# A change to a kernel

A Trainium2 kernel in raw Bass. Each change is traced through the code before it is run; then its result is given, and at the end why.

## The inputs

From the reference program:

~~~python
kernel_name = 'mk_lm_tower_d1_tok_ids768_r4_c7bfab'
~~~

The reference program's inputs, by name, type and shape:

~~~text
x: int32 [32, 128]
mask_BS_i1_0: int32 [32, 128]
pos_BS: int32 [32, 128]
L0_tok_word_emb: float32 [30522, 192]
L0_tok_pos_emb: float32 [128, 192]
L0_tok_type_emb: float32 [2, 192]
L0_tok_gamma: float32 [192]
L0_tok_beta: float32 [192]
L0_attn_Wk: float32 [192, 192]
L0_attn_Wq: float32 [192, 192]
L0_attn_Wv: float32 [192, 192]
L0_ffn_router_w: float32 [8, 192]
L0_ffn_w1: float32 [8, 512, 192]
L0_ffn_w2: float32 [8, 192, 512]
~~~

## The kernel

This version passes the check below. Parts that the changes do not touch are left out, as marked.

~~~python
import concourse.bass as bass
from concourse import mybir
from contextlib import ExitStack
def tower_kernel(nc, ids, pt_rows, word_emb, pos_emb, type_emb, gamma, beta,
                 wq, wk, wv_t, router_t, w1_t, w2_t, out):
    fp32, fp16, bf16, i32, u32 = (mybir.dt.float32, mybir.dt.float16, mybir.dt.bfloat16,
                                  mybir.dt.int32, mybir.dt.uint32)
    ALU = mybir.AluOpType
    ACT = mybir.ActivationFunctionType
    AX = mybir.AxisListType.X
    P = 128
    D = word_emb.shape[1]
    D2 = D - P
    TILES = ids.shape[1]
# ... lines 15 to 18 left out
    TOP = 2
    CH = 4
    CHUNKS = TILES // CH
    PAIRS = TILES // 2
# ... lines 23 to 25 left out
    SLOTS = (TOP * TOKENS + E * (P - 1)) // P
# ... lines 27 to 29 left out
    TRASH = PADS * TOP * P
    LEAD = 2
    ctx = ExitStack()
    with ctx:
# ... lines 34 to 38 left out
        y_rows = nc.dram_tensor("y_rows", (TOP * TOKENS + TRASH, D), fp32, kind="Internal").ap()
# ... lines 40 to 53 left out
        before = sb("before", [P, P], bf16)
        ones_b = sb("ones_b", [P, P], bf16)
        mean_w = sb("mean_w", [P, P])
        ones_f = sb("ones_f", [P, P])
        part = sb("part", [P, 2])
        part_i = sb("part_i", [P, 2], i32)
# ... lines 60 to 64 left out
        ids_sb = sb("ids_sb", [P, TILES], i32)
# ... lines 66 to 69 left out
        pt_ids = [sb(f"pt_ids{n}", [P, 2, CH * P], i32) for n in range(2)]
# ... lines 71 to 104 left out
        x2 = sb("x2", [P, CH, D])
        rows = [sb(f"rows{n}", [P, CH, ROW], fp16) for n in range(4)]
        x2T = sb("x2T", [P, CH, 3, P], fp16)
        rt_f = sb("rt_f", [P, 2, E])
        rt = sb("rt", [P, 4, E], fp16)
# ... lines 110 to 115 left out
        idxf = sb("idxf", [P, CH, TOP])
        picked = sb("picked", [P, TOP, TILES, E])
        top_p = sb("top_p", [P, TOP, TILES])
        marks = sb("marks", [P, CH + 1, E], bf16)
        place = sb("place", [P, CH, E])
        place_k = sb("place_k", [P, TOP, CH, E])
        slot_f = sb("slot_f", [P, TOP, CH])
        slot = [sb(f"slot{n}", [P, TOP, CH], i32) for n in range(2)]
# ... lines 124 to 126 left out
        sqs = sb("sqs", [P, 7])
        scale_i = sb("scale_i", [P, 4, 2], i32)
        scale = sb("scale", [P, 8])
        cnt = sb("cnt", [P, E])
        cnt_i = sb("cnt_i", [P, E], i32)
# ... lines 132 to 136 left out
        e_i = sb("e_i", [P, SLOTS], i32)
        row_i = sb("row_i", [P, SLOTS], i32)
        base_i = sb("base_i", [P, E], i32)
# ... lines 140 to 144 left out
        y_sb = [carve((D,)) for n in range(4)]
        y_to = [sb(f"y_to{n}", [P, 1], i32) for n in range(4)]
        imp = sb("imp", [P, E])
        bal = sb("bal", [P, TOP, TILES, E])
        wgt = sb("wgt", [P, TOP, TILES])
        wsum = sb("wsum", [P, TILES])
        junk = [bal[:].rearrange("p k t e -> p (k t e)").bitcast(bf16)[:, n * I:(n + 1) * I] for n in range(2)]
        word_f = word[:].rearrange("p t d -> p (t d)")
        n_pads = PADS * ROW // 2
        pads = word_f[:, 0:n_pads].rearrange("p (n r) -> p n r", n=PADS)
        passed = word_f[:, n_pads:n_pads + SLOTS * E].rearrange("p (t e) -> p t e", e=E)
        BACK = 2
# ... lines 157 to 168 stand in the diff
        s_w1in, s_w2in, s_rin = sem("w1_in"), sem("w2_in"), sem("router_in")
        s_word = [sem(f"words_in{n}") for n in range(2)]
        s_pt = [sem(f"pt_ids_in{n}") for n in range(2)]
        s_const = sem("const_ready")
        s_vc, s_ac, s_gc = sem("vector_step"), sem("squares_done"), sem("gpsimd_step")
        s_ac2 = sem("scalar_step")
        s_alone = sem("waits_alone")
        s_tab = sem("tables_ready")
        s_wqk, s_wqk_sb = sem("wqk_done"), sem("wqk_ready")
        s_oh, s_emb, s_embadd = sem("onehot_ready"), sem("emb_done"), sem("emb_added")
        s_wv, s_hv, s_coef = sem("word_variances_ready"), sem("h_variances_ready"), sem("coefs_ready")
        s_wg, s_hg, s_bg = sem("word_guesses_ready"), sem("h_guesses_ready"), sem("batch_guesses_ready")
        s_rowvar, s_bv = sem("rowvar_ready"), sem("batch_var_done")
        s_r2v, s_r2 = sem("second_variances_ready"), sem("second_guesses_ready")
        s_r2c, s_x2 = sem("second_coefs_ready"), sem("x2_ready")
# ... lines 184 to 189 left out
        s_lgx, s_ex, s_mk, s_rk = sem("logits_shifted"), sem("exp_ready"), sem("marks_ready"), sem("ranks_done")
        s_slot = sem("slots_ready")
        s_scat = [sem(f"scattered{n}") for n in range(4)]
        s_sq, s_sqs, s_scale = sem("squares_ready"), sem("squares_summed"), sem("scale_ready")
        s_whi, s_wlo = sem("w_high_ready"), sem("w_low_ready")
# ... lines 195 to 204 left out
        class Steps:
            def __init__(self, eng, s):
                self.eng, self.s, self.n = eng, s, 0
            def did(self, ins):
                self.n += 1
                ins.then_inc(self.s, 1)
                return self.n
            def wait(self, link=None):
                self.eng.wait_ge(self.s, self.n if link is None else link)
        def alone(eng):
            eng.sem_inc(s_alone, 1)
        def need(eng, s, n):
            if n > 0:
                eng.wait_ge(s, n)
        def mm(out_, lhsT, rhs, start, stop):
            return nc.tensor.matmul(out_, lhsT, rhs, start=start, stop=stop)
# ... lines 221 to 230 left out
        def _(sp):
# ... lines 232 to 236 left out
            def chunk_ids(k):
                need(sp, s_oh, k - 1)
# ... lines 239 to 246 left out
            sp.dma_start(rt_f[:, 0, :], router_t[0:P, :]).then_inc(s_rin, 16)
            sp.dma_start(rt_f[0:D2, 1, :], router_t[P:D, :]).then_inc(s_rin, 16)
            sp.dma_start(rt_f[D2:P, 1, :], router_t[P:D, :]).then_inc(s_rin, 16)
# ... lines 250 to 253 left out
            for k in range(2, CHUNKS):
                chunk_ids(k)
            sp.wait_ge(s_wlo, 2)
# ... lines 257 to 267 left out
            for n in range(4):
                sp.wait_ge(s_scat[n], 16 * TOP * CH * (CHUNKS // 4))
# ... lines 270 to 278 left out
            y_v = y_rows[0:TOP * TOKENS, :].rearrange("(b p k) d -> p b (k d)", p=P, k=TOP)
            for g in range(TILES // BACK):
                need(sp, s_fin, g - backs + 1)
# ... lines 282 to 286 left out
        def _(pool):
# ... lines 288 to 297 left out
            links.did(gp.memset(ones_f[:], 1.0))
# ... lines 299 to 309 left out
            for dst, pat, mult in ((iota_e[:], [[1, E]], 0), (token2[:], [[2 * P, TILES]], 2),
                                   (base[:], [[REGION, E]], 0), (tile_no[:], [[1, SLOTS]], 0)):
                links.did(gp.iota(dst, pat, base=0, channel_multiplier=mult,
                                  allow_small_or_imprecise_dtypes=True))
            links.wait()
            gp.nop().then_inc(s_const, 1)
            pool.wait_ge(s_ids, 16)
            def words(c):
                need(pool, s_word[c % 2], 16 * CH * (c // 2))
                for t in range(c * CH, (c + 1) * CH):
                    gp.indirect_dma_start(word[:, t, :], None, word_emb,
                                          bass.IndirectOffsetOnAxis(ids_sb[:, t:t + 1], 0))\
                      .then_inc(s_word[c % 2], 16)
            words(0)
            words(1)
            for c in range(2, CHUNKS):
# ... lines 326 to 332 stand in the diff
                    links.did(gp.iota(pads[:, :, D + 1], [[TOP * P, PADS]], base=TOP * TOKENS, channel_multiplier=TOP,
                                      allow_small_or_imprecise_dtypes=True))
                    links.wait()
                    gp.nop().then_inc(s_pads, 1)
                pool.wait_ge(s_slot, r + 1)
                for k in range(TOP):
                    for t in range(CH):
                        gp.indirect_dma_start(sorted_rows, bass.IndirectOffsetOnAxis(slot[r % 2][:, k, t:t + 1], 0),
                                              rows[n][:, t, :], None).then_inc(s_scat[n], 16)
            with pool.Fori(0, SLOTS // 4) as i:
                for q in range(4):
# ... lines 344 to 348 left out
        def _(pe):
# ... lines 350 to 352 left out
            def multiply_wq_wk():
                pe.wait_ge(s_attw, 6 * 16)
                for m, (lo, n) in enumerate(((0, P), (P, D2))):
                    mm(g[0:n, m * D:(m + 1) * D], wq_sb[:, 0, lo:lo + n], wk_sb[:, 0, :], True, False)
                    last = mm(g[0:n, m * D:(m + 1) * D], wq_sb[0:D2, 1, lo:lo + n], wk_sb[0:D2, 1, :], False, True)
                last.then_inc(s_wqk, 1)
            def embed(k, q):
                if q == 0:
                    pe.wait_ge(s_oh, k + 1)
                need(pe, s_embadd, 2 * k + q)
                for u in range(2):
                    dst = emb[:, u * D:(u + 1) * D]
                    t = slice((2 * q + u) * P, (2 * q + u + 1) * P)
                    for n in range(3):
                        mm(dst, onehot[:, 0, t], tab_p[n][:, 0, :], n == 0, False)
                    last = mm(dst, onehot[:, 1, t], type_p[:], False, True)
# ... lines 369 to 375 stand in the diff
                pe.wait_ge(s_xn, j + 1)
                need(pe, s_xtsb, j)
                for u in range(2):
                    nc.tensor.transpose(xt[:, u * P:(u + 1) * P], xn[par][:, u, 0:P], ident[:])
                    last = nc.tensor.transpose(xt[0:D2, (2 + u) * P:(3 + u) * P], xn[par][:, u, P:D], ident[:])
                last.then_inc(s_xt, 1)
            def project(j):
                par = j % 2
                if j == 0:
                    pe.wait_ge(s_wqk_sb, 1)
                pe.wait_ge(s_xtsb, j + 1)
                need(pe, s_gsb, j)
                for m, (lo, n) in enumerate(((0, P), (P, D2))):
                    dst = g[0:n, m * 2 * P:(m + 1) * 2 * P]
                    mm(dst, wqk[:, 0, lo:lo + n], xnT[par][:, 0, :], True, False)
                    last = mm(dst, wqk[0:D2, 1, lo:lo + n], xnT[par][0:D2, 1, :], False, True)
                last.then_inc(s_g, 1)
                need(pe, s_vsb, j)
                for u in range(2):
                    dst = v[:, u * D:(u + 1) * D]
                    mm(dst, xnT[par][:, 0, u * P:(u + 1) * P], wv_sb[:, 0, :], True, False)
                    last = mm(dst, xnT[par][0:D2, 1, u * P:(u + 1) * P], wv_sb[0:D2, 1, :], False, True)
                last.then_inc(s_v, 1)
            def scores(j):
                par = j % 2
                pe.wait_ge(s_gsb, j + 1)
                need(pe, s_ptsb, j)
                for u in range(2):
                    dst, c = s[:, u * P:(u + 1) * P], slice(u * P, (u + 1) * P)
                    mm(dst, gT[par][:, 0, c], xnT[par][:, 0, c], True, False)
                    last = mm(dst, gT[par][0:D2, 1, c], xnT[par][0:D2, 1, c], False, True)
# ... lines 407 to 412 left out
            def attend(j):
                par = j % 2
                need(pe, s_res, j)
                if j == 0:
                    pe.wait_ge(s_sqs, 2)
                    mm(o[:, 2 * D:2 * D + 1], ones_f[:], sqs[:, 1:2], True, True)
                pe.wait_ge(s_ptsb, j + 1)
                pe.wait_ge(s_vsb, j + 1)
                for u in range(2):
                    last = mm(o[:, u * D:(u + 1) * D], prT[par][:, u, :], v_sb[par][:, u, :], True, True)
                last.then_inc(s_o, 1)
            x2t = x2t_b[:].bitcast(fp16)
            def transpose_rows(r, q):
                pe.wait_ge(s_rows, r + 1)
                need(pe, s_x2tsb, 2 * r + q)
                for u in range(2):
                    for k in range(3):
                        at = (3 * u + k) * P
                        last = nc.tensor.transpose(x2t[:, at:at + P],
                                                   rows[r % 4][:, 2 * q + u, k * P:(k + 1) * P], ident16[:])
                last.then_inc(s_x2t, 1)
            def logits(r):
                need(pe, s_slot, r)
                need(pe, s_bg, min(r + 5, CHUNKS))
                for t in range(CH):
                    pe.wait_ge(s_x2tsb, 2 * r + t // 2 + 1)
                    for k, (a, b) in enumerate(((0, 0), (1, 0), (0, 1), (2, 2), (2, 3))):
                        last = mm(small[:, t * E:(t + 1) * E], x2T[:, t, a, :], rt[:, b, :], k == 0, k == 4)
# ... lines 441 to 459 stand in the diff
                    mm(o[:, 2 * D:2 * D + 1], ones_f[:], sqs[:, 2:3], True, True).then_inc(s_sq, 1)
                if pair(j):
                    scores(j)
# ... lines 463 to 468 stand in the diff
                        project(j + 1)
                    if chunk(c - 2):
                        transpose_rows(c - 2, 0)
                    if pair(j):
                        transpose_p(j)
                    if chunk(c - 2):
                        transpose_rows(c - 2, 1)
                    if pair(j + 2):
                        transpose_xn(j + 2)
# ... lines 478 to 489 stand in the diff
                        transpose_p(j)
                    if pair(j + 2):
                        transpose_xn(j + 2)
            pe.wait_ge(s_slot, CHUNKS)
            mm(bank[7][:, 0:TILES * E], ones_f[:], probs[:].rearrange("p t e -> p (t e)"), True, True)\
                .then_inc(s_imp, 1)
            xt_b = bank[0][:].bitcast(fp16)
            h_b, ht_b, y_b = [bank[1], bank[2]], [bank[3], bank[4]], [bank[5], bank[6]]
            for x in (s_xft,):
                pe.sem_inc(x, 4)
            for x in (s_h1, s_ht, s_y):
# ... lines 501 to 507 left out
            def experts(t, q, r):
# ... lines 509 to 523 left out
                if not fixed or 1 <= t <= SLOTS:
# ... lines 525 to 527 left out
                    for k, (a, b) in enumerate(((0, 0), (1, 0), (0, 1), (2, 2), (2, 3))):
                        last = mm(h_b[(q - 1) % 2][:], xT[(q - 1) % 2][:, a, :],
# ... lines 530 to 537 left out
                if not fixed or 3 <= t:
                    e = loaded[0][4 + q - 3]
                    par = (q - 3) % 2
                    if fixed and t == 3:
                        pe.wait_ge(s_wlo, 3)
                    pe.wait_ge(s_lo, t - 3 + 1 + LEAD)
                    pe.wait_ge(s_ysb, t - 5 + 1 + LEAD)
                    for c in range(IC):
                        at = e * (IC * 2 * D) + c * 2 * D
                        mm(y_b[par][:, 0:2 * D], hT[par][:, 0, c, :], w2_f[:, bass.ds(at, 2 * D)], c == 0, False)
                        last = mm(y_b[par][:, 0:D], hT[par][:, 1, c, :], w2_f[:, bass.ds(at, D)], False, c == IC - 1)
                    last.then_inc(s_y, 1)
            pe.wait_ge(s_plan, 1)
            pe.wait_ge(s_wlo, 2)
# ... lines 552 to 554 left out
        def _(dve):
# ... lines 556 to 558 left out
            def newton(n, link, var, eps_value, done):
                y, t = root_0[:, n, :], root_t[:, n, :]
                if link == 0:
                    return did(ve.scalar_tensor_tensor(out=t, in0=y, scalar=-0.5, in1=y, op0=ALU.mult, op1=ALU.mult))
                wait(done)
                if link == 1:
                    return did(ve.scalar_tensor_tensor(out=t, in0=var, scalar=eps_value, in1=t, op0=ALU.add, op1=ALU.mult))
                return did(ve.scalar_tensor_tensor(out=root[:, n, :], in0=t, scalar=1.5, in1=y, op0=ALU.add, op1=ALU.mult))
# ... lines 567 to 569 left out
            did(ve.tensor_tensor(tab_r[:], tab[:], tab_p[0][:], ALU.subtract)); wait()
            did(ve.tensor_copy(tab_p[1][:], tab_r[:])); wait()
            did(ve.tensor_tensor(tab_r[:], tab_r[:], tab_p[1][:], ALU.subtract)); wait()
# ... lines 573 to 578 left out
            ve.nop().then_inc(s_tab, 1)
            dve.wait_ge(s_gb, 32)
            u0, sh = scale_i, 23
            sc = scale[:].bitcast(i32)
            def exponent(dst, src, mul, add):
                did(ve.tensor_scalar(dst, src, mul, add, ALU.mult, ALU.add)); wait()
                did(ve.tensor_scalar(dst, dst, sh, None, ALU.arith_shift_left)); wait()
            def exponent_of(n):
                u = u0[:, n, 0:1]
                did(ve.tensor_copy(sqs[:, 3 + n:4 + n], bank[4][:, 2 * D:2 * D + 1])); wait()
                did(ve.tensor_scalar(u, sqs[:, 3 + n:4 + n].bitcast(i32), 24, None, ALU.logical_shift_right)); wait()
                return u
            def low(dst, src, hi, by):
                return ve.scalar_tensor_tensor(out=dst, in0=src, scalar=by, in1=hi, op0=ALU.mult, op1=ALU.subtract)
            def sum_squares(n, squares, cols):
                dve.wait_ge(s_ac, squares)
                ve.reduce_sum(sqs[:, n:n + 1], sq[:, n, 0:cols], axis=AX).then_inc(s_sqs, 1)
            def w1_scales():
                u = exponent_of(1)
                exponent(sc[:, 0:1], u, -1.0, 202.0)
                exponent(sc[:, 1:2], u, 1.0, 52.0)
                exponent(sc[:, 4:5], u, -1.0, 198.0)
                exponent(sc[:, 5:6], u, 1.0, 56.0)
                ve.nop().then_inc(s_scale, 1)
            def w2_scales():
                u = exponent_of(2)
                exponent(sc[:, 2:3], u, -1.0, 202.0)
                exponent(sc[:, 3:4], u, 1.0, 52.0)
                did(ve.tensor_tensor(scale[:, 6:7], scale[:, 3:4], scale[:, 5:6], ALU.mult)); wait()
                ve.nop().then_inc(s_scale, 1)
            def keep_wqk():
# ... lines 610 to 612 left out
                ve.nop().then_inc(s_wqk_sb, 1)
            w2_s = stage[:].rearrange("p e a i -> p (e a i)")[:, 0:E * IC * D].rearrange("p (e c d) -> p e c d", e=E, c=IC)
            def weights(j, part):
                if j == 0 and part == 0:
                    sum_squares(1, 17, 16)
                if W1_HIGH < j <= W1_HIGH + 8 and part % 2 == 0:
                    if part == 0:
                        dve.wait_ge(s_whi, j - W1_HIGH)
                    n = 2 * (j - W1_HIGH - 1) + part // 2
                    e, k = n // 2, n % 2
                    done = did(low(w1[:, e, 2 * k + 1, :], stage[:, e, k, :], w1[:, e, 2 * k, :], scale[:, 0:1]))
                    if n == 15:
                        wait(done)
                        ve.nop().then_inc(s_wlo, 1)
                if j == W2_SUM - 1 and part == 3:
                    sum_squares(2, 33, 16)
# ... lines 629 to 646 stand in the diff
                did(ve.tensor_scalar(onehot[:, 0, :], pt_ids[k % 2][:, 0, :], part[:, 0:1], None, ALU.is_equal))
                ve.tensor_scalar(onehot[:, 1, :], pt_ids[k % 2][:, 1, :], part[:, 1:2], None, ALU.is_equal)\
                    .then_inc(s_oh, 1)
            def add_words(k, q):
                t = CH * k + 2 * q
                dve.wait_ge(s_word[k % 2], 16 * CH * (k // 2 + 1))
                dve.wait_ge(s_emb, 2 * k + q + 1)
                ve.tensor_tensor(word[:, t:t + 2, :], word[:, t:t + 2, :],
                                 bank[5][:, 0:2 * D].rearrange("p (u d) -> p u d", u=2), ALU.add).then_inc(s_embadd, 1)
                return 2 * k + q + 1
            def word_stats(k, q, added):
                dve.wait_ge(s_embadd, added)
# ... lines 659 to 661 left out
            def aggregate(mv, st, done, ready):
                wait(done)
# ... lines 664 to 666 left out
                ve.nop().then_inc(ready, 1)
            def gamma_root(k, link, done=None):
                if link == 0:
                    dve.wait_ge(s_wg, k + 1)
                return newton(0, link, mv_w[:, :, 1], 1e-12, done)
            def gamma_part(k, u):
                for t in (2 * u, 2 * u + 1):
                    last = did(ve.scalar_tensor_tensor(out=word[:, CH * k + t, :], in0=word[:, CH * k + t, :],
                                                       scalar=mv_w[:, t, 0:1], in1=gb[:, 0, :],
                                                       op0=ALU.subtract, op1=ALU.mult))
                return last
            def beta_part(k, u, done):
                wait(done)
                for t in (2 * u, 2 * u + 1):
                    last = did(ve.scalar_tensor_tensor(out=h[:, CH * k + t, :], in0=word[:, CH * k + t, :],
                                                       scalar=root[:, 0, t:t + 1], in1=gb[:, 1, :],
                                                       op0=ALU.mult, op1=ALU.add))
                return last
            def h_stats(k, u, done):
                wait(done)
# ... lines 687 to 689 left out
            def row_variance(k, link, done=None):
                if link == 0:
                    dve.wait_ge(s_hv, k + 1)
                    return did(ve.tensor_scalar(var_eps[:], mv_h[:, :, 1], 1e-5, None, ALU.add))
                wait(done)
                if link == 1:
                    return did(ve.reciprocal(root_t[:, 1, :], var_eps[:]))
                ve.tensor_tensor(rowvar[:], root_t[:, 1, :], mv_h[:, :, 1], ALU.mult).then_inc(s_rowvar, 1)
            def coefs(k, link, done=None):
                tiles = slice(CH * k, CH * (k + 1))
                y, t, both = root[:, 1, :], root_t[:, 1, :], root_t[:, 2, :]
                if link == 0:
                    dve.wait_ge(s_hg, k + 1)
                    dve.wait_ge(s_bg, k + 1)
                    did(ve.scalar_tensor_tensor(out=both, in0=batch_var[:], scalar=1e-5, in1=var_eps[:],
                                                op0=ALU.add, op1=ALU.mult))
                    return did(ve.tensor_tensor(y, root_0[:, 1, :], root_0[:, 2, :], ALU.mult))
                wait(done)
                if link == 1:
                    return did(ve.scalar_tensor_tensor(out=t, in0=y, scalar=-0.5, in1=y, op0=ALU.mult, op1=ALU.mult))
                if link == 2:
                    return did(ve.tensor_tensor(t, t, both, ALU.mult))
                if link == 3:
                    return did(ve.scalar_tensor_tensor(out=coef1[:, tiles], in0=t, scalar=1.5, in1=y,
                                                       op0=ALU.add, op1=ALU.mult))
                ve.scalar_tensor_tensor(out=shift1[:, tiles], in0=mv_h[:, :, 0], scalar=-1.0, in1=coef1[:, tiles],
                                        op0=ALU.mult, op1=ALU.mult).then_inc(s_coef, 1)
            def row_max(j):
                dve.wait_ge(s_s, j + 1)
                need(dve, s_p, j - 1)
# ... lines 720 to 724 left out
            def residual(j, done):
# ... lines 726 to 729 left out
                wait(done)
                for u in range(2):
                    last = did(ve.scalar_tensor_tensor(out=h[:, 2 * j + u, :], in0=bank[4][:, u * D:(u + 1) * D],
                                                       scalar=rinv[par][:, u:u + 1], in1=h[:, 2 * j + u, :],
                                                       op0=ALU.mult, op1=ALU.add))
                return last
            def residual_stats(j, done):
                wait(done)
                ve.nop().then_inc(s_res, 1)
# ... lines 739 to 741 left out
            def residual_aggr(j, done):
                wait(done)
                for u in range(2):
                    last = did(ve.bn_aggr(mv2[:, 2 * j + u, :], st2[j % 2][:, u, :]))
                return last
            def residual_end(j, done):
                if j % 2:
                    wait(done)
                    ve.nop().then_inc(s_r2v, 1)
            def second_coefs(r, link, done=None):
                m = mv2[:, CH * r:CH * (r + 1), :]
                if link == 0:
                    dve.wait_ge(s_r2, r + 1)
                if link < 3:
                    return newton(3, link, m[:, :, 1], 1e-5, done)
                wait(done)
# ... lines 758 to 774 stand in the diff
                if link == 0:
                    dve.wait_ge(s_lg, r + 1)
                    return did(ve.tensor_reduce(lmax[:], lgp, axis=AX, op=ALU.max))
                wait(done)
                ve.tensor_tensor(lg[:], lgp, lmax[:].unsqueeze(2).to_broadcast([P, CH, E]), ALU.subtract)\
                    .then_inc(s_lgx, 1)
            def choose(r, link, done=None):
                tiles = slice(CH * r, CH * (r + 1))
                if link == 0:
                    dve.wait_ge(s_ex, r + 1)
                    return did(ve.reduce_sum(esum[:], lg[:], axis=AX))
                wait(done)
                if link == 1:
                    return did(ve.reciprocal(lmax[:], esum[:]))
                if link == 2:
                    return did(ve.tensor_tensor(probs[:, tiles, :], lg[:], lmax[:].unsqueeze(2).to_broadcast([P, CH, E]),
                                                ALU.mult))
                if link == 3:
                    for t in range(CH):
                        last = did(ve.max(top8[:, t, :], probs[:, CH * r + t, :]))
                    return last
                if link == 4:
                    for t in range(CH):
                        last = did(ve.max_index(idx8[:, t, :], top8[:, t, :], probs[:, CH * r + t, :]))
                    return last
                if link == 5:
                    return did(ve.tensor_copy(idxf[:], idx8[:, :, 0:TOP]))
                if link == 6:
                    for k in range(TOP):
                        did(ve.tensor_tensor(picked[:, k, tiles, :], iota_e[:].unsqueeze(1).to_broadcast([P, CH, E]),
                                             idxf[:, :, k:k + 1].to_broadcast([P, CH, E]), ALU.is_equal))
                    meta = rows[r % 4][:].bitcast(fp32)
                    did(ve.tensor_copy(meta[:, :, D], idxf[:, :, 0]))
                    did(ve.tensor_copy(meta[:, :, D + 1], token2[:, tiles]))
                    return did(ve.tensor_copy(top_p[:, :, tiles].rearrange("p k t -> p t k"), top8[:, :, 0:TOP]))
                ve.tensor_tensor(marks[:, 0:CH, :], picked[:, 0, tiles, :], picked[:, 1, tiles, :], ALU.add)\
                    .then_inc(s_mk, 1)
            def find_places(r, link, done=None):
                tiles = slice(CH * r, CH * (r + 1))
                rk = bank[7][:, AT_RANKS:AT_RANKS + (CH + 1) * E].rearrange("p (t e) -> p t e", e=E)
                if link == 0:
                    dve.wait_ge(s_rk, r + 1)
                    return did(ve.tensor_tensor(place[:], rk[:, 0:CH, :], base[:].unsqueeze(1).to_broadcast([P, CH, E]),
                                                ALU.add))
                wait(done)
                if link == 1:
                    for k in range(TOP):
                        did(ve.tensor_tensor(place_k[:, k, :, :], place[:], picked[:, k, tiles, :], ALU.mult))
                    return did(ve.tensor_tensor(base[:], base[:], rk[:, CH, :], ALU.add))
                if link == 2:
                    return did(ve.reduce_sum(slot_f[:], place_k[:], axis=AX))
# ... lines 826 to 855 stand in the diff
                weights(j, 1)
                if attn: residual_end(j - 1, at_r)
                if embed: word_stats(c + 4, 0, added)
                weights(j, 2)
                if pair(j + 1):
                    row_max(j + 1)
# ... lines 862 to 868 stand in the diff
                if norm: at_b1 = beta_part(c + 3, 1, at_b0)
                if second: at_2 = second_coefs(c - 1, 2, at_2)
                if attn: at_r = invert(j - 1)
                if norm: h_stats(c + 3, 0, at_b0)
                if second: second_coefs(c - 1, 3, at_2)
# ... lines 874 to 887 stand in the diff
                    need(dve, s_coef, c + 3)
                    aggregate(mv_h, st_h, at_h, s_hv)
                if attn: at_r = residual_aggr(j - 1, at_r)
                weights(j, 1)
                if embed: added = add_words(c + 4, 1)
                if attn: residual_end(j - 1, at_r)
                if router: at_l = shift_logits(c - 2, 0)
                if embed: at_e = word_stats(c + 4, 1, added)
                if router: shift_logits(c - 2, 1, at_l)
                if embed: aggregate(mv_w, st_w, at_e, s_wv)
                if chunk(c + 5):
                    one_hots(c + 5)
# ... lines 900 to 913 stand in the diff
                    odd_step(j, j // 2)
            wait()
            did(ve.tensor_copy(base_i[:], base[:])); wait()
            ve.nop().then_inc(s_base, 1)
            did(ve.tensor_scalar(cnt[:], iota_e[:], float(-REGION), float(P - 1), ALU.mult, ALU.add)); wait()
            did(ve.tensor_tensor(cnt_i[:], base[:], cnt[:], ALU.add)); wait()
            did(ve.tensor_scalar(cnt_i[:], cnt_i[:], 7, None, ALU.logical_shift_right)); wait()
            did(ve.tensor_copy(tiles_e[:], cnt_i[:])); wait()
            did(ve.tensor_tensor(upto[:], upto[:], tiles_e[:].unsqueeze(1).to_broadcast([P, E, E]), ALU.mult))
            did(ve.tensor_scalar(jump[:], tiles_e[:], float(-P), float(REGION), ALU.mult, ALU.add)); wait()
            did(ve.reduce_sum(last_e[:], upto[:], axis=AX)); wait()
# ... lines 925 to 928 left out
            did(ve.tensor_tensor(passed, passed, jump[:].unsqueeze(1).to_broadcast([P, SLOTS, E]), ALU.mult)); wait()
            did(ve.tensor_copy(e_i[:], e_f[:]))
            did(ve.reduce_sum(row_f[:], passed, axis=AX)); wait()
            did(ve.scalar_tensor_tensor(out=row_i[:], in0=tile_no[:], scalar=float(P), in1=row_f[:],
                                        op0=ALU.mult, op1=ALU.add)); wait()
            ve.nop().then_inc(s_plan, 1)
            for e in range(E):
                dve.wait_ge(s_whi, 8 + e + 1)
                done = did(low(w2[:, e, :, 1, :], w2_s[:, e], w2[:, e, :, 0, :], scale[:, 2:3]))
            wait(done)
            ve.nop().then_inc(s_wlo, 1)
# ... lines 940 to 942 left out
            did(ve.tensor_scalar(imp[:], imp[:], -1.0, 1.0 - 0.9, ALU.add, ALU.mult)); wait()
            did(ve.tensor_scalar(imp[:], imp[:], 1.0, 0.01, ALU.add, ALU.add)); wait()
            for k in range(TOP):
                did(ve.tensor_tensor(bal[:, k], picked[:, k], imp[:].unsqueeze(1).to_broadcast([P, TILES, E]), ALU.mult))
# ... lines 947 to 949 left out
            did(ve.tensor_tensor(wgt[:], wgt[:], top_p[:], ALU.mult)); wait()
            did(ve.tensor_tensor(wsum[:], wgt[:, 0, :], wgt[:, 1, :], ALU.add)); wait()
            did(ve.reciprocal(wsum[:], wsum[:])); wait()
            did(ve.tensor_tensor(wgt[:], wgt[:], wsum[:].unsqueeze(1).to_broadcast([P, TOP, TILES]), ALU.mult)); wait()
# ... lines 954 to 956 left out
            def experts(t, q, r):
                fixed = isinstance(t, int)
                if not fixed or t >= 3:
# ... lines 960 to 962 left out
                    ve.scalar_tensor_tensor(out=y_sb[m][:], in0=bank[5 + m % 2][:, 0:D], scalar=scale[:, 6:7],
                                            in1=y_lo[m % 2][:], op0=ALU.mult, op1=ALU.add).then_inc(s_ysb, 1)
# ... lines 965 to 970 left out
                if not fixed or 1 <= t <= SLOTS:
                    par = (q - 1) % 2
                    dve.wait_ge(s_hi, t)
                    ve.scalar_tensor_tensor(out=hT[par][:, 1, :, :], in0=bank[3 + par][:].rearrange("p (c k) -> p c k", c=IC),
                                            scalar=scale[:, 4:5], in1=hT[par][:, 0, :, :],
                                            op0=ALU.mult, op1=ALU.subtract).then_inc(s_lo, 1)
            run_experts(dve, experts)
            for g in range(TILES // BACK):
                dve.wait_ge(s_back[g % backs], 16 * (g // backs + 1))
                done = [None] * BACK
                for k in range(TOP):
                    for u in range(BACK):
                        t = BACK * g + u
                        if k > 0:
                            wait(done[u])
                        done[u] = did(ve.scalar_tensor_tensor(out=h[:, t, :], in0=back[g % backs][:, u, k, :],
                                                              scalar=wgt[:, k, t:t + 1], in1=h[:, t, :],
                                                              op0=ALU.mult, op1=ALU.add))
                wait()
                ve.nop().then_inc(s_fin, 1)
        @block.scalar
        def _(act):
# ... lines 993 to 997 left out
            def guess(n, var, eps_col, done):
                links.did(ac.activation(root_ln[:, n, :], var, ACT.Ln, bias=eps[:, eps_col:eps_col + 1])); links.wait()
                ac.activation(root_0[:, n, :], root_ln[:, n, :], ACT.Exp, scale=-0.5).then_inc(done, 1)
# ... lines 1001 to 1006 left out
            def batch_guess(k):
                act.wait_ge(s_bv, k + 1)
                links.did(ac.copy(batch_var[:], bank[7][:, AT_BATCH:AT_BATCH + CH])); links.wait()
                guess(2, batch_var[:], 1, s_bg)
# ... lines 1011 to 1013 left out
            def normalise(j):
                act.wait_ge(s_coef, j // 2 + 1)
                need(act, s_xt, j - 1)
# ... lines 1017 to 1021 left out
            def keep_xnT(j):
                act.wait_ge(s_xt, j + 1)
                need(act, s_s, j - 1)
                need(act, s_v, j - 1)
                ac.copy(xnT[j % 2][:, 0, :], bank[0][:, 0:2 * P])
                ac.copy(xnT[j % 2][0:D2, 1, :], bank[0][0:D2, 2 * P:4 * P]).then_inc(s_xtsb, 1)
            def keep_g(j):
                act.wait_ge(s_g, j + 1)
                need(act, s_s, j - 1)
                ac.copy(gT[j % 2][:, 0, :], bank[1][:, 0:2 * P])
                ac.copy(gT[j % 2][0:D2, 1, :], bank[1][0:D2, 2 * P:4 * P]).then_inc(s_gsb, 1)
            def keep_v(j):
                act.wait_ge(s_v, j + 1)
                need(act, s_o, j - 1)
                ac.copy(v_sb[j % 2][:].rearrange("p u d -> p (u d)"), bank[2][:, 0:2 * D]).then_inc(s_vsb, 1)
            def softmax(j):
                par = j % 2
                act.wait_ge(s_max, j + 1)
                need(act, s_pt_, j - 1)
                need(act, s_res, j - 1)
# ... lines 1042 to 1045 left out
            def keep_pT(j):
                act.wait_ge(s_pt_, j + 1)
                need(act, s_o, j - 1)
                ac.copy(prT[j % 2][:].rearrange("p u k -> p (u k)"), bank[3][:, 2 * P:4 * P]).then_inc(s_ptsb, 1)
            def second_norm(r):
                act.wait_ge(s_r2c, r + 1)
                need(act, s_rows, r)
                for t in range(CH):
                    last = ac.activation(x2[:, t, :], h[:, CH * r + t, :], ACT.Identity, scale=root[:, 3, t:t + 1],
                                         bias=shift2[:, t:t + 1])
                last.then_inc(s_x2, 1)
            def keep_x2T(r, q):
                need(act, s_lg, r)
# ... lines 1059 to 1061 left out
            def exp_logits(r):
                act.wait_ge(s_lgx, r + 1)
                ac.activation(lg[:], lg[:], ACT.Exp, scale=scale[:, 7:8]).then_inc(s_ex, 1)
# ... lines 1065 to 1088 left out
                        square_w2(n)
            nc.scalar.preload_act_table_set("natural_log_exp_and_others")
            act.wait_ge(s_eps, 2)
            act.wait_ge(s_rin, 48)
            ac.activation(junk[0][:, 0:2 * E], rt_f[:].rearrange("p a e -> p (a e)"), ACT.Square,
                          accum_out=sq[:, 0, 0:1]).then_inc(s_ac, 1)
            for j in STEPS:
                c = j // 2
                if pair(j):
                    softmax(j)
                if j % 2 == 0:
                    if chunk(c + 3):
# ... lines 1101 to 1108 stand in the diff
                if pair(j + 2):
                    normalise(j + 2)
                if j % 2 == 0:
                    if chunk(c - 2):
                        keep_x2T(c - 2, 0)
                if pair(j):
                    keep_pT(j)
                if j % 2 == 0 and chunk(c - 2):
                    keep_x2T(c - 2, 1)
                if pair(j + 2):
# ... lines 1119 to 1124 stand in the diff
                    else:
                        second_norm(c - 1)
                weights(j)
            act.wait_ge(s_scale, 2)
            for e in range(E):
                ac.activation(w2[:, e, :, 0, :], w2_s[:, e], ACT.Copy, scale=scale[:, 2:3]).then_inc(s_whi, 1)
            nc.scalar.preload_act_table_set("silu_and_others")
            for x in (s_xftsb, s_hs):
                act.sem_inc(x, LEAD)
            def experts(t, q, r):
                fixed = isinstance(t, int)
                if not fixed or 1 <= t <= SLOTS:
# ... lines 1137 to 1170 left out
    E, I, D = L0_ffn_w1.shape
# ... lines 1172 to 1196 left out
~~~

## The check

Each version is built for the chip and then run in the instruction-level simulator with its race detector on. The run must end, and the outputs must be finite and agree with the reference within bounds. A version can fail by a data race, a semaphore race, a deadlock, NaN or inf, wrong values, a read of memory that it has not written, or a refusal by the build. The simulator fills memory that was never written with NaN and refuses most reads of bytes that still belong to an earlier tile.

## Change 1, to the kernel above

~~~diff
--- before.py
+++ after.py
@@ -157,12 +157,13 @@
         backs = TILES // (TOP * BACK)
         back = [word[:, TOP * BACK * n:TOP * BACK * (n + 1), :].rearrange("p (b k) d -> p b k d", k=TOP)
                 for n in range(backs)]
-        STEPS = range(-8, PAIRS + 6)
+        STEPS = range(-8, PAIRS + 5)
         def chunk(k):
             return 0 <= k < CHUNKS
         def pair(j):
             return 0 <= j < PAIRS
         W1_HIGH, W2_SQUARES, W2_SUM = 2, 12, 17
+        ROUTER_SUM = -2
         AT_RANKS, AT_BATCH = CH * E, (2 * CH + 1) * E
         bank = [ctx.enter_context(nc.psum_tensor(f"bank{n}", [P, 512], fp32)) for n in range(8)]
         s_ids, s_small, s_attw, s_gb = sem("ids_in"), sem("small_in"), sem("attn_w_in"), sem("gb_in")
@@ -326,7 +327,7 @@
                 words(c)
             for r in range(CHUNKS):
                 n = r % 4
-                if r == CHUNKS - 4:
+                if r == CHUNKS - 5:
                     pool.wait_ge(s_rowvar, CHUNKS)
                     links.did(gp.memset(pads, 0.0))
                     links.wait()
@@ -369,7 +370,7 @@
                 last.then_inc(s_emb, 1)
             def batch_mean(k):
                 pe.wait_ge(s_rowvar, k + 1)
-                need(pe, s_lgx, k - 5 + 1)
+                need(pe, s_slot, k - 5 + 1)
                 mm(small[:, AT_BATCH:AT_BATCH + CH], mean_w[:], rowvar[:], True, True).then_inc(s_bv, 1)
             def transpose_xn(j):
                 par = j % 2
@@ -441,19 +442,19 @@
                 last.then_inc(s_lg, 1)
             def ranks(r):
                 pe.wait_ge(s_mk, r + 1)
-                need(pe, s_bg, min(r + 6, CHUNKS))
                 at = AT_RANKS
                 mm(small[:, at:at + (CH + 1) * E], before[:], marks[:].rearrange("p t e -> p (t e)"), True, False)
                 for t in range(CH):
                     last = mm(small[:, at + (t + 1) * E:at + (CH + 1) * E], ones_b[:],
                               marks[:, t:t + 1, :].to_broadcast([P, CH - t, E]), False, t == CH - 1)
                 last.then_inc(s_rk, 1)
-            pe.wait_ge(s_sqs, 1)
-            mm(o[:, 2 * D:2 * D + 1], ones_f[:], sqs[:, 0:1], True, True).then_inc(s_sq, 1)
             for j in STEPS:
                 c = j // 2
                 if j == -3:
                     multiply_wq_wk()
+                if j == ROUTER_SUM:
+                    pe.wait_ge(s_sqs, 1)
+                    mm(o[:, 2 * D:2 * D + 1], ones_f[:], sqs[:, 0:1], True, True).then_inc(s_sq, 1)
                 if j == W2_SUM:
                     pe.wait_ge(s_sqs, 3)
                     need(pe, s_res, PAIRS)
@@ -463,6 +464,8 @@
                 if pair(j - 1):
                     attend(j - 1)
                 if j % 2 == 0:
+                    if chunk(c - 3):
+                        ranks(c - 3)
                     if chunk(c + 4):
                         embed(c + 4, 0)
                     if pair(j + 1):
@@ -478,12 +481,10 @@
                     if chunk(c + 2):
                         batch_mean(c + 2)
                 else:
-                    if chunk(c - 3):
-                        ranks(c - 3)
+                    if chunk(c + 4):
+                        embed(c + 4, 1)
                     if pair(j + 1):
                         project(j + 1)
-                    if chunk(c + 4):
-                        embed(c + 4, 1)
                     if chunk(c - 2):
                         logits(c - 2)
                     if pair(j):
@@ -629,18 +630,18 @@
                 if j == W2_SUM and part == 0:
                     dve.wait_ge(s_sq, 2)
                     w2_scales()
-            sum_squares(0, 1, 1)
-            dve.wait_ge(s_sq, 1)
-            u = exponent_of(0)
-            exponent(sqs[:, 6:7].bitcast(i32), u, -1.0, 202.0)
-            exponent(sc[:, 7:8], u, 1.0, 52.0)
-            for k in range(2):
-                did(ve.tensor_scalar(rt[:, 2 * k, :], rt_f[:, k, :], sqs[:, 6:7], None, ALU.mult))
-            wait()
-            for k in range(2):
-                did(low(rt[:, 2 * k + 1, :], rt_f[:, k, :], rt[:, 2 * k, :], sqs[:, 6:7]))
-            wait()
-            ve.nop().then_inc(s_wlo, 1)
+            def router_parts():
+                dve.wait_ge(s_sq, 1)
+                u = exponent_of(0)
+                exponent(sqs[:, 6:7].bitcast(i32), u, -1.0, 202.0)
+                exponent(sc[:, 7:8], u, 1.0, 52.0)
+                for k in range(2):
+                    did(ve.tensor_scalar(rt[:, 2 * k, :], rt_f[:, k, :], sqs[:, 6:7], None, ALU.mult))
+                wait()
+                for k in range(2):
+                    did(low(rt[:, 2 * k + 1, :], rt_f[:, k, :], rt[:, 2 * k, :], sqs[:, 6:7]))
+                wait()
+                ve.nop().then_inc(s_wlo, 1)
             def one_hots(k):
                 need(dve, s_emb, 2 * k)
                 dve.wait_ge(s_pt[k % 2], 16 * (k // 2 + 1))
@@ -758,17 +759,20 @@
                 ve.scalar_tensor_tensor(out=shift2[:], in0=m[:, :, 0], scalar=-1.0, in1=root[:, 3, :],
                                         op0=ALU.mult, op1=ALU.mult).then_inc(s_r2c, 1)
             segs = ((0, P, 0, P), (P, D, 2 * P, 2 * P + D2))
-            def row_parts(r):
+            def row_parts(r, link, done=None):
                 row = rows[r % 4]
-                dve.wait_ge(s_x2, r + 1)
-                need(dve, s_scat[r % 4], 16 * TOP * CH * (r // 4))
-                for a, b, lo, hi in segs:
-                    last = did(ve.tensor_copy(row[:, :, lo:hi], x2[:, :, a:b]))
-                wait(last)
-                for a, b, lo, hi in segs:
-                    last = did(ve.tensor_tensor(row[:, :, lo + b - a:hi + b - a], x2[:, :, a:b], row[:, :, lo:hi],
-                                                ALU.subtract))
-                wait(last)
+                if link == 0:
+                    dve.wait_ge(s_x2, r + 1)
+                    need(dve, s_scat[r % 4], 16 * TOP * CH * (r // 4))
+                    for a, b, lo, hi in segs:
+                        last = did(ve.tensor_copy(row[:, :, lo:hi], x2[:, :, a:b]))
+                    return last
+                wait(done)
+                if link == 1:
+                    for a, b, lo, hi in segs:
+                        last = did(ve.tensor_tensor(row[:, :, lo + b - a:hi + b - a], x2[:, :, a:b], row[:, :, lo:hi],
+                                                    ALU.subtract))
+                    return last
                 ve.nop().then_inc(s_rows, 1)
             def shift_logits(r, link, done=None):
                 lgp = bank[7][:, 0:CH * E].rearrange("p (t e) -> p t e", t=CH)
@@ -826,30 +830,26 @@
                 need(dve, s_scat[(r - 2) % 4], 16 * TOP * CH * ((r - 2) // 4 + 1))
                 ve.tensor_copy(slot[r % 2][:], slot_f[:]).then_inc(s_slot, 1)
             def even_step(j, c):
-                router, attn, batch, norm, embed = chunk(c - 3), pair(j - 1), chunk(c + 2), chunk(c + 3), chunk(c + 4)
+                places, attn, batch, norm, embed = chunk(c - 3), pair(j - 1), chunk(c + 2), chunk(c + 3), chunk(c + 4)
                 last_pair = j == PAIRS
                 if last_pair: at_r = residual_aggr(j - 1, residual_stats(j - 1, residual(j - 1, invert(j - 1))))
                 if last_pair: residual_end(j - 1, at_r)
                 attn = attn and not last_pair
-                if router: at_c = choose(c - 3, 0)
                 if batch: at_v = row_variance(c + 2, 0)
-                if router: at_c = choose(c - 3, 1, at_c)
+                if norm: at_g = gamma_root(c + 3, 0)
                 if batch: at_v = row_variance(c + 2, 1, at_v)
-                if router: at_c = choose(c - 3, 2, at_c)
+                if norm: at_g = gamma_root(c + 3, 1, at_g)
                 if batch: row_variance(c + 2, 2, at_v)
-                if norm: at_g = gamma_root(c + 3, 0)
-                if router: at_c = choose(c - 3, 3, at_c)
-                if norm: at_g = gamma_root(c + 3, 1, at_g)
-                if router: at_c = choose(c - 3, 4, at_c)
                 if norm: at_g = gamma_root(c + 3, 2, at_g)
-                if router: at_c = choose(c - 3, 5, at_c)
                 if attn: at_r = invert(j - 1)
                 weights(j, 0)
-                if router: at_c = choose(c - 3, 6, at_c)
+                if places: at_f = find_places(c - 3, 0)
                 if attn: at_r = residual(j - 1, at_r)
-                if router: choose(c - 3, 7, at_c)
+                if places: at_f = find_places(c - 3, 1, at_f)
                 if norm: gamma_part(c + 3, 0)
+                if places: at_f = find_places(c - 3, 2, at_f)
                 if attn: at_r = residual_stats(j - 1, at_r)
+                if places: find_places(c - 3, 3, at_f)
                 if norm: gamma_end[0] = gamma_part(c + 3, 1)
                 if attn: at_r = residual_aggr(j - 1, at_r)
                 if embed: added = add_words(c + 4, 0)
@@ -862,7 +862,7 @@
                 weights(j, 3)
             def odd_step(j, c):
                 second, attn, batch, norm, embed = chunk(c - 1), pair(j - 1), chunk(c + 2), chunk(c + 3), chunk(c + 4)
-                places, router = chunk(c - 3), chunk(c - 2)
+                router = chunk(c - 2)
                 if second: at_2 = second_coefs(c - 1, 0)
                 if norm: at_b0 = beta_part(c + 3, 0, gamma_end[0])
                 if second: at_2 = second_coefs(c - 1, 1, at_2)
@@ -874,14 +874,10 @@
                 if batch: at_k = coefs(c + 2, 0)
                 if norm: at_h = h_stats(c + 3, 1, at_b1)
                 if batch: at_k = coefs(c + 2, 1, at_k)
-                if places: at_f = find_places(c - 3, 0)
                 if batch: at_k = coefs(c + 2, 2, at_k)
-                if places: at_f = find_places(c - 3, 1, at_f)
                 if batch: at_k = coefs(c + 2, 3, at_k)
-                if places: at_f = find_places(c - 3, 2, at_f)
                 if batch: coefs(c + 2, 4, at_k)
                 if attn: at_r = residual(j - 1, at_r)
-                if places: find_places(c - 3, 3, at_f)
                 weights(j, 0)
                 if attn: at_r = residual_stats(j - 1, at_r)
                 if norm:
@@ -900,14 +896,28 @@
                 weights(j, 2)
                 if pair(j + 1):
                     row_max(j + 1)
-                if second:
-                    row_parts(c - 1)
+                if second: at_p = row_parts(c - 1, 0)
+                if router: at_c = choose(c - 2, 0)
+                if second: at_p = row_parts(c - 1, 1, at_p)
+                if router: at_c = choose(c - 2, 1, at_c)
+                if second: row_parts(c - 1, 2, at_p)
+                if router:
+                    at_c = choose(c - 2, 2, at_c)
+                    at_c = choose(c - 2, 3, at_c)
+                    at_c = choose(c - 2, 4, at_c)
+                    at_c = choose(c - 2, 5, at_c)
+                    at_c = choose(c - 2, 6, at_c)
+                    choose(c - 2, 7, at_c)
                 weights(j, 3)
             one_hots(0)
             gamma_end = [None]
             for j in STEPS:
-                if j == -3:
+                if j == ROUTER_SUM - 1:
+                    sum_squares(0, 1, 1)
+                if j == -2:
                     keep_wqk()
+                if j == ROUTER_SUM + 1:
+                    router_parts()
                 if j % 2 == 0:
                     even_step(j, j // 2)
                 else:
@@ -1101,8 +1111,6 @@
                         embedding_guess(c + 3)
                     if chunk(c + 2):
                         first_guess(c + 2)
-                    if chunk(c - 3):
-                        exp_logits(c - 3)
                 if pair(j + 1):
                     keep_g(j + 1)
                     keep_v(j + 1)
@@ -1119,6 +1127,8 @@
                     keep_xnT(j + 2)
                 if j % 2 == 0 and chunk(c + 2):
                     batch_guess(c + 2)
+                if j % 2 and chunk(c - 2):
+                    exp_logits(c - 2)
                 if chunk(c - 1):
                     if j % 2 == 0:
                         second_guess(c - 1)
~~~

### Trace

1. Hunks in order.
- STEPS ends at PAIRS+5; new constant ROUTER_SUM = -2.
- Pool: the pads block (pads is part of word) moves from r == CHUNKS-4 to CHUNKS-5; s_rowvar, s_pads.
- batch_mean: wait on s_lgx becomes a wait on s_slot; bank 7.
- ranks: its s_bg wait goes; bank 7.
- PE: the router sum moves from before the loop to j = -2 (bank 4, s_sqs, s_sq).
- PE: ranks(c-3) moves from odd to even steps, after attend; embed(c+4,1) moves before project.
- DVE: the router split becomes router_parts (rt, scale col 7, sqs, s_wlo), called at j = -1; sum_squares(0) at j = -3; keep_wqk at j = -2.
- row_parts is split in links; choose(c-2) goes to the odd step's end; find_places(c-3) to the even step.
- ACT: exp_logits(c-2) moves to odd steps, before second_norm.

2. Sizes. `rt_f[D2:P, 1, :]` takes D2 rows, so D2 = 64 and D = 192. PE at j == W2_SUM = 17 needs s_res = PAIRS, and attend(j-1) of the last pair must precede it, while `last_pair` is j == PAIRS. This fits PAIRS = 16, TILES = 32, CHUNKS = 8; STEPS is then -8..20. Does anything need step 21? logits(7), choose(7) and exp_logits(7) fall at c = 9, j = 19. ranks(7) and find_places(7) fall at c = 10, j = 20. Printed weight steps end at 17. The final `pe.wait_ge(s_slot, CHUNKS)` gets its eighth increment at j = 20. Closed.

3. Router start. ACT increments s_ac to 1 before its loop; DVE at j = -3 waits for it and raises s_sqs to 1; PE at j = -2 waits for that, writes o column 384 and raises s_sq to 1; DVE at j = -1 reads bank 4. Could PE's wait close a cycle? DVE reaches the start of j = -3 needing only PE steps up to -4. DVE at j = -2 needs PE's embed of step -2, behind the matmul, whose input already exists. No cycle.
Is bank 4 used meanwhile? The next writer is attend(0) at j = 1, behind `pe.wait_ge(s_sqs, 2)`, which DVE raises at j = 0 after router_parts has waited for its reads. s_sqs stays in the order 1, 2, 3.

4. rt and scale col 7 are now written at j = -1. Who reads first without naming s_wlo = 1? logits(0) at j = 5 waits s_x2tsb, which follows transposes behind s_rows, which DVE raises after router_parts ended in wait(). exp_logits(0) waits s_lgx, later still on DVE. rt_f's DMA reaches DVE through ACT's s_rin wait and s_ac. s_wlo remains router 1, w1 2 (j = 10), w2 3.

5. Removed PE wait before the loop: mean_w is read by batch_mean(0) at j = -4, now ahead of the s_sqs wait. batch_mean waits s_rowvar from DVE. DVE's and PE's own s_const waits are in lines left out, so nothing printed shows that ordering absent. Embed's operands come behind s_oh, raised by DVE after the tables were built.

6. keep_wqk at j = -2 follows PE's multiply at -3; project(0) at j = -1 waits s_wqk_sb before rewriting bank 1. Closed.

7. Bank 7 has three users: DVE (logits, ranks), ACT (batch) and PE writes. Take c = 4. At j = 8 PE issues ranks(1) after s_mk = 2. Can ACT still be reading the batch columns? The last batch_mean was batch_mean(5) at j = 6; logits(1) at j = 7 needed s_bg = min(1+5, 8) = 6, so batch_guess(5) had copied. The removed wait was for the old position only. DVE's reads of logits(1) ended before exp, hence before s_mk.
Then batch_mean(6) at j = 8 needs s_slot = 6-4 = 2. find_places(1) raises exactly 2 after its rank reads. So PE does not write under DVE's read. ACT reads batch 6 next; DVE's next bank-7 read is shift_logits(2) behind logits(2), which needs s_bg = 7, batch_guess(6). No two engines overlap. PSUM collision is by bank × quadrant in the Trainium skill, and every pair here is semaphore ordered.
First trip: batch_mean(4) at j = 4 needs s_slot 0; no bank-7 reader exists before logits(0) at j = 5. ranks(0) at j = 6 follows logits(0), which needed s_bg = 5. Last trips: c+2 > 7 from c = 6, and min caps the wait at 8. Accumulation groups in the bank are never open together, since each is issued whole.

8. Deadlock, middle trip, odd j = 9, c = 4. PE: scores(9), attend(8), embed(8,1) out of range, project(10), logits(2) (s_slot 2 from DVE j = 8, s_bg 7 from ACT j = 8). DVE: shift_logits(2), row_max(10), row_parts(3,0), choose(2,0). row_max(10) needs PE's scores(10) at the start of step 10, before ranks(2). ranks(2) waits s_mk = 3, given at the end of DVE step 9. PE therefore has scores and attend behind it when it stops.
ACT: exp_logits(2) follows keep_xnT(11), whose transpose follows logits(2) on PE; s_lgx comes from DVE before row_max. second_norm(3) then gives s_x2 = 4. No cycle.
Even j = 8: PE blocks at batch_mean(6) for find_places(1,3). DVE before that needs s_rk 2 (ranks, earlier on PE) and s_o (attend, earlier). row_max(9), which needs the next PE step, is later on DVE. Closed.
embed(c+4,1), early in odd steps, needs add_words(c+4,0), done in DVE's previous even step before its row_max. Closed.

9. Buffers. marks: choose(r,7) at j = 2r+5 overwrites what ranks(r-1) read at 2r+4; find_places(r-1) on DVE waited s_rk. lg and lmax: choose(0) waits s_ex, so shift and exp are complete; the next shift is two steps on. picked: choose 7 waited for link 6. rows meta of r = c-2 is written in columns D and D+1 (fp16 384–387), outside the transposed 0–383 and in another buffer than row_parts(c-1); the scatter waits s_slot. The row_parts links keep `wait(done)` between copy and subtract and before the nop on s_rows. slot[r%2] keeps its s_scat wait; scat(r-2) depends only on slot r-2.

10. Even step without choose: row_variance and gamma_root alternate. Did removed waits cover a read? Each link after link 0 has its own `wait(done)`, root rows 0 and 1 differ, and rowvar's previous reader ended before s_bg of the prior chunk, which coefs waited for. Closed.

11. Pool pads at r = 3 waits s_rowvar 8, raised at j = 10. Could that need scatter 3? Slot 3 appears only at j = 12, and the first waiter on scatter 3 is find_places(5) at j = 16. Is word dead then? row_variance(7) waits s_hv 8, behind h_stats(7) and beta_part(7), the latter the last reader of word. Safe, and the same condition as before.

12. Weighing: no fault is certain in any printed line. The riskiest new access is PE's writing of bank 7 beside DVE's rank reads, closed by `need(pe, s_slot, k - 5 + 1)` together with logits' s_slot wait. The remaining doubt is s_const in lines left out. Forecast: the version passes.

Verdict before the run: it passes the check (chance of passing: 88 in 100).

### Result

The version passed the check.

## Why change 1 passed

A near version deadlocked:

~~~text
DeadlockException: Deadlock detected!
simulate(): machine quiescent with 16 timeline(s) still parked — deadlock:
  Core 0: PE waits for DVE, DVE waits for PE.
  The program has branches, so an instruction said to be still to come may never run.
  Core 0: PE is stuck at I-1128 (Matmult, kernel.py:221): logits_shifted (Sem154) is 1 and must be >= 2. DVE I-3256 (TensorTensor, kernel.py:784) would add 1, but comes 66 instructions after I-3156, where DVE is stuck; 6 more instructions would add to it.
[cut]
~~~

From that version to this one:

~~~diff
--- before.py
+++ after.py
@@ -443,5 +443,4 @@
             def ranks(r):
                 pe.wait_ge(s_mk, r + 1)
-                need(pe, s_lgx, min(r + 2, CHUNKS))
                 at = AT_RANKS
                 mm(small[:, at:at + (CH + 1) * E], before[:], marks[:].rearrange("p t e -> p (t e)"), True, False)
~~~

It could most easily break at `ranks(c - 3)`, now issued on PE in the even step before `logits(c - 2)` of the following odd step. What keeps it right is that `ranks` waits only on `pe.wait_ge(s_mk, r + 1)`, which DVE gives at the end of the preceding odd step.

The near version also had `need(pe, s_lgx, min(r + 2, CHUNKS))`. For `ranks(0)` at j = 6 that asks for 2, as the message says: logits_shifted is 1 and must be >= 2. The second increment is `shift_logits(1)` at j = 7, which needs `logits(1)`, queued behind `ranks(0)` on PE. DVE reaches `find_places(0, 0)` first, where `dve.wait_ge(s_rk, r + 1)` needs that same `ranks(0)`. I-3156 is likely that instruction, since the message does not name its wait.

Removing the line is safe for bank 7: `logits(r)` already waited for `s_bg` at `min(r + 5, CHUNKS)`, which covers the last batch mean issued before `ranks(r)`. DVE's logit reads finish before `s_mk`. The rule, that a wait must not need work queued behind it on its own engine, comes from the code and the message. The old `s_bg` wait of `min(r + 6, CHUNKS)`, if kept at the new place, would likewise wait for `batch_mean(r + 5)`, later in the same PE step (not run).

On a chip. No chip run of this version is shown, and a pass in the simulator leaves that open.

The trace in hindsight. The forecast was right. Step 8 decided the ordering of `ranks`, and step 7 the bank.

Step 7, "no bank-7 reader exists before logits(0) at j = 5", is false: ACT's `batch_guess(0)` to `batch_guess(3)` copy from bank 7 before that. `dve.wait_ge(s_bg, k + 1)` in `coefs` orders each before the next `row_variance`, and so before the next `batch_mean`.

Step 9, "scat(r-2) depends only on slot r-2", is false for scatter 3: Pool first passes `pool.wait_ge(s_rowvar, CHUNKS)`. Step 11 covers it.

Step 5 rested on left-out `s_const` waits; the pass settles that doubt for the simulator. The inferred 8 chunks agree with the message's 1 + 1 + 6 increments.

To carry over. When a block moves earlier in an engine's in-order stream, check each of its waits for an increment that depends on work now queued behind it, and find which earlier wait still covers what a dropped wait protected.
